# A change to a kernel

A Trainium2 kernel in raw Bass. Each change is traced through the code before it is run; then its result is given, and at the end why.

## The inputs

From the reference program:

~~~python
kernel_name = 'mk_adj_resnorm_d1_adj_r2_a086b0'
_drawn_inputs = setup_inputs
def setup_inputs(seed: int=0):
    np.random.seed(seed)
    _w = jnp.asarray
    def _rec_inputs():
        import jax
        import jax.numpy as jnp
        _gk = jax.random.key(seed)
        x = -0.0005963 + 1.001 * jax.random.normal(jax.random.fold_in(_gk, 1), (2048, 256), jnp.float32)
        _a = jax.random.bernoulli(jax.random.fold_in(_gk, 2), 0.00195312, (2048, 2048))
        _a = jnp.logical_or(_a, jnp.swapaxes(_a, -1, -2))
        _a = jnp.logical_or(_a, jnp.eye(2048, dtype=bool))
        _af = _a.astype(jnp.float32)
        adj = _af
        return (x, adj)
    x, adj = _rec_inputs()
    def _L0_gnn_setup():
        import jax, jax.numpy as jnp
        import numpy as np
        N = 3072
        D_IN = 256
        D_OUT = 256
        DENSITY = 0.005
        key = jax.random.key(seed)
        ks = jax.random.split(key, 12)
        x = jax.random.normal(ks[0], (N, D_IN), dtype=jnp.float32)
        adj_a = (jax.random.uniform(ks[1], (N, N)) < DENSITY).astype(jnp.float32)
        adj_b = (jax.random.uniform(ks[2], (N, N)) < DENSITY).astype(jnp.float32)
        W_sa = jax.random.normal(ks[3], (D_IN, D_OUT), dtype=jnp.float32) * (1.414 / np.sqrt(D_IN + D_OUT))
        a_sa = jax.random.normal(ks[4], (1, 2 * D_OUT), dtype=jnp.float32) * (1.414 / np.sqrt(1 + 2 * D_OUT))
        stdv = 1.0 / np.sqrt(D_OUT)
        W_gcnb = jax.random.uniform(ks[5], (D_IN, D_OUT), minval=-stdv, maxval=stdv, dtype=jnp.float32)
        b_gcnb = jax.random.uniform(ks[6], (D_OUT,), minval=-stdv, maxval=stdv, dtype=jnp.float32)
        s = 1.0 / np.sqrt(2 * D_IN)
        Wa = jax.random.uniform(ks[7], (1, 2 * D_IN), minval=-s, maxval=s, dtype=jnp.float32)
        ba = jax.random.uniform(ks[8], (1,), minval=-s, maxval=s, dtype=jnp.float32)
        Wb = jax.random.uniform(ks[9], (1, 2 * D_IN), minval=-s, maxval=s, dtype=jnp.float32)
        bb = jax.random.uniform(ks[10], (1,), minval=-s, maxval=s, dtype=jnp.float32)
        return {'x': x, 'adj_a': adj_a, 'adj_b': adj_b, 'W_sa': W_sa, 'a_sa': a_sa, 'W_gcnb': W_gcnb, 'b_gcnb': b_gcnb, 'Wa': Wa, 'ba': ba, 'Wb': Wb, 'bb': bb}
    _L0_gnn_all = _L0_gnn_setup()
    _L0_gnn_in = {k: v for k, v in _L0_gnn_all.items() if k in ('W_sa', 'a_sa', 'W_gcnb', 'b_gcnb', 'Wa', 'ba', 'Wb', 'bb')}
    del _L0_gnn_all
    return {'x': x, 'adj': adj, 'L0_gnn_W_sa': _L0_gnn_in['W_sa'], 'L0_gnn_a_sa': _L0_gnn_in['a_sa'], 'L0_gnn_W_gcnb': _L0_gnn_in['W_gcnb'], 'L0_gnn_b_gcnb': _L0_gnn_in['b_gcnb'], 'L0_gnn_Wa': _L0_gnn_in['Wa'], 'L0_gnn_ba': _L0_gnn_in['ba'], 'L0_gnn_Wb': _L0_gnn_in['Wb'], 'L0_gnn_bb': _L0_gnn_in['bb']}
def setup_inputs(seed=0):
    import zlib
    import numpy as np
    out = dict(_drawn_inputs(seed))
    spreads = {}
    factors = {'L0_gnn_a_sa': 2.97, 'L0_gnn_b_gcnb': 8.0, 'L0_gnn_Wa': 2.918}
    for name, (base, spread) in spreads.items():
        noise = np.random.default_rng([zlib.crc32(name.encode()), seed]).standard_normal(out[name].shape)
        drawn = base * np.exp(spread * noise) if base else spread * noise
        out[name] = jnp.asarray(drawn.astype(out[name].dtype))
    for name, factor in factors.items():
        out[name] = (out[name] * factor).astype(out[name].dtype)
    return out
~~~

## The kernel

This version passes the check below. Parts that the changes do not touch are left out, as marked.

~~~python
from contextlib import ExitStack
import concourse.bass as bass
from concourse import mybir
P = 128
ALU = mybir.AluOpType
ACT = mybir.ActivationFunctionType
F32 = mybir.dt.float32
F32R = mybir.dt.float32r
BF16 = mybir.dt.bfloat16
SLOPE = 0.01
EPS_ATTN = 1e-5
EPS_NORM = 1e-5
def gnn_layer(nc, x, adj, W_sa, a_sa, W_gcnb, b_gcnb, Wa, ba, Wb, bb, out):
    N, D = x.shape
    TILES = N // P
    KC = D // P
    QB = 4
    QPT = TILES // QB
    QUADS = TILES * QPT
    GT = 2
    QPG = GT * QPT
    GROUPS = TILES // GT
    ROWS = 4
    ADJ_IN, ADJ_TURNED, ADJ_T = 3, 3, 6
    FULL, E = 2, 4
    PRO = 4
    FIRST = PRO
    LAST = TILES - 1
    WARM = (7, 1, 1, 2)
    PAIRS = TILES // 2
    LINE = 16
    C_LR = D
    C_G = D + LINE
    C_NBR = C_G + D
    C_OWN = C_NBR + 2
    WC = 2 * (D + LINE)
    G_COLS, E_COLS = D + 4, D + 2
    FW = 2 * D + LINE
    LO_PASS = slice(0, D)
    HI_PASS_G = slice(D, 2 * D + 4)
    HI_PASS_E = slice(D, 2 * D + 2)
    FEAT = slice(0, D)
    SMALL_HI = slice(D, D + 2)
    SMALL_LO = slice(D + 2, D + 4)
    SCALE_HI, SCALE_LO = 2 * D, 2 * D + 1
    with ExitStack() as ctx:
        def sb(name, shape, dt=F32):
            return ctx.enter_context(nc.sbuf_tensor(name, shape, dt))
        def psum(name):
            return ctx.enter_context(nc.psum_tensor(name, [P, 512], F32))
        def sem(name):
            return ctx.enter_context(nc.semaphore(name))
        ident = sb("ident", [P, P])
        w_raw = sb("w_raw", [P, KC, WC])
        w_hi = sb("w_hi", [P, KC, WC], F32R)
        w_lo = sb("w_lo", [P, KC, WC], F32R)
        gate_rows = sb("gate_rows", [4 * KC, P])
        a_row = sb("a_row", [1, 2 * D])
        ones_row = sb("ones_row", [1, P])
        bias_row = sb("bias_row", [P, D])
        x_in = sb("x_in", [P, PAIRS, 2, D])
        score_n99 = sb("score_n99", [P, TILES, 2])
        small_g = sb("small_g", [P, TILES, 4])
        node_scale = sb("node_scale", [P, TILES, 1])
        row_eps = sb("row_eps", [P, TILES])
        sl_row = sb("sl_row", [P, N])
        sl_tiles = sb("sl_tiles", [TILES, P])
        sl_dram = nc.dram_tensor("sl_dram", [TILES, P], F32, kind="Internal").ap()
# ... lines 69 to 72 left out
        expo = sb("expo", [P, 2, TILES, GT * P])
        adjT = sb("adjT", [P, ADJ_T, QB * P], F32R)
        e_full = sb("e_full", [P, FULL, QB * P])
        e_hi = sb("e_hi", [P, E, QB * P], F32R)
        e_lo = sb("e_lo", [P, E, QB * P], F32R)
        xT_hi = e_hi[:, 2:4].rearrange("p e (t d) -> p (e t) d", d=D)
        xT_lo = e_lo[:, 2:4].rearrange("p e (t d) -> p (e t) d", d=D)
        row = sb("row", [P, ROWS, D])
        gates = sb("gates", [P, 2, 4])
# ... lines 82 to 86 left out
        tr = [psum(f"tr{i}") for i in range(4)]
        acc_e = [psum(f"acc_e{i}") for i in range(2)]
        acc_g = [psum(f"acc_g{i}") for i in range(2)]
        w_sa_in = sem("w_sa_in")
        a_in = sem("a_in")
        w_gcnb_in = sem("w_gcnb_in")
        gate_rows_in = sem("gate_rows_in")
        biases_in = sem("biases_in")
        x_loaded = [sem(f"x_loaded{i}") for i in range(PAIRS)]
        adj_loaded = [sem(f"adj_loaded{i}") for i in range(ADJ_IN)]
        turned = [sem(f"turned{i}") for i in range(ADJ_TURNED)]
# ... lines 98 to 101 left out
        small_g_ready = sem("small_g_ready")
        gate_cols_tr = sem("gate_cols_tr")
        warm_ready = sem("warm_ready")
        ones_ready = sem("ones_ready")
        a_spread = sem("a_spread")
        score_w = sem("score_w")
        w_sa_hi = sem("w_sa_hi")
        w_sa_lo = sem("w_sa_lo")
        w_gcnb_hi = sem("w_gcnb_hi")
        w_gcnb_lo = sem("w_gcnb_lo")
        small_hi = sem("small_hi")
        score_w_lo = sem("score_w_lo")
        gate_w_lo = sem("gate_w_lo")
        xT_tr = sem("xT_tr")
        xT_hi_ready = sem("xT_hi_ready")
        xT_lo_ready = sem("xT_lo_ready")
        proj_e_done = sem("proj_e_done")
        proj_g_done = sem("proj_g_done")
        node_scale_ready = sem("node_scale_ready")
        h_hi_ready = sem("h_hi_ready")
        h_lo_ready = sem("h_lo_ready")
        scale_col_hi = sem("scale_col_hi")
        scale_col_lo = sem("scale_col_lo")
        y_hi_ready = sem("y_hi_ready")
        y_lo_ready = sem("y_lo_ready")
        sl_tr = sem("sl_tr")
        sl_spread = sem("sl_spread")
# ... lines 129 to 164 left out
        out_rows = out.rearrange("(t p) d -> t p d", p=P)
        LOADED = 16
        BIASES = 3 * LOADED
        SPREAD = 2
        sl_banks = [tr[2], tr[1]]
        block = ctx.enter_context(nc.Block())
        def node_tiles():
            return range(2, TILES - 2)
        @block.sync
        def _(sp):
            nc.sync.dma_start(x_in[:, 0], x_pairs[0]).then_inc(x_loaded[0], 16)
            nc.sync.dma_start(gate_rows[0:2 * KC, :],
                              Wa.rearrange("o (c p) -> (o c) p", p=P)).then_inc(gate_rows_in, 16)
            nc.sync.dma_start(gate_rows[2 * KC:4 * KC, :],
                              Wb.rearrange("o (c p) -> (o c) p", p=P)).then_inc(gate_rows_in, 16)
            nc.sync.dma_start(a_row[:], a_sa).then_inc(a_in, 16)
            for n in range(1, PAIRS):
                nc.sync.dma_start(x_in[:, n], x_pairs[n]).then_inc(x_loaded[n], 16)
            nc.sync.dma_start(bias_row[:], b_gcnb.partition_broadcast(P)).then_inc(biases_in, 16)
            nc.sync.dma_start(gate_bias[:, 0:1], ba.partition_broadcast(P)).then_inc(biases_in, 16)
            nc.sync.dma_start(gate_bias[:, 1:2], bb.partition_broadcast(P)).then_inc(biases_in, 16)
            def turn_adj(t):
                sp.wait_ge(adj_loaded[t % ADJ_IN], LOADED * (t // ADJ_IN + 1))
                if t >= ADJ_TURNED:
                    for parity in range(2):
                        sp.wait_ge(adjT_ready[parity], QPT // 2 * (t - ADJ_TURNED + 1))
                nc.sync.dma_start_transpose(adj_turned[:, t % ADJ_TURNED],
                                            adj_in[:, t % ADJ_IN]).then_inc(turned[t % ADJ_TURNED], 16)
            def store_row(t):
                sp.wait_ge(out_ready, t + 1)
                nc.sync.dma_start(out_rows[t], row[:, t % ROWS]).then_inc(stored[t % ROWS], 16)
            for t in range(2 * ADJ_TURNED):
                turn_adj(t)
            for t in range(TILES):
                store_row(t)
                if t + 2 * ADJ_TURNED < TILES:
                    turn_adj(t + 2 * ADJ_TURNED)
            for s in range(ROWS):
                sp.wait_ge(stored[s], LOADED * (TILES // ROWS))
        @block.gpsimd
        def _(pool):
            nc.gpsimd.memset(ident[:], 0.0).then_inc(ident_zero, 1)
            pool.wait_ge(ident_zero, 1)
            nc.gpsimd.affine_select(out=ident[:], in_=ident[:], compare_op=ALU.not_equal, fill=1.0, base=0,
                                    pattern=[[-1, P]], channel_multiplier=1).then_inc(ident_ready, 1)
            nc.gpsimd.memset(ones_row[:], 1.0).then_inc(ones_ready, 1)
            nc.gpsimd.memset(norm_consts[:, 0:1], EPS_NORM).then_inc(norm_consts_ready, 1)
            nc.gpsimd.memset(norm_consts[:, 1:2], -0.5).then_inc(norm_consts_ready, 1)
            pool.wait_ge(norm_consts_ready, 2)
            def load_adj(t):
                if t >= ADJ_IN:
                    pool.wait_ge(turned[t % ADJ_TURNED], LOADED * (t // ADJ_TURNED))
                nc.gpsimd.dma_start(adj_in[:, t % ADJ_IN], adj_rows[t]).then_inc(adj_loaded[t % ADJ_IN], 16)
            def deviation(t):
                pool.wait_ge(mom_ready, t + 1)
                nc.gpsimd.tensor_tensor(rstd[:, t % 2], moments[:, t % ROWS, 1:2], norm_consts[:, 0:1],
                                        ALU.add).then_inc(var_ready, 1)
                pool.wait_ge(var_ready, t + 1)
                nc.gpsimd.tensor_tensor(rstd[:, t % 2], rstd[:, t % 2], norm_consts[:, 1:2],
                                        ALU.pow).then_inc(rstd_ready, 1)
            def normalise(t):
                deviation(t)
                pool.wait_ge(rstd_ready, t + 1)
                nc.gpsimd.tensor_scalar(row[:, t % ROWS], row[:, t % ROWS], moments[:, t % ROWS, 0:1], rstd[:, t % 2],
                                        ALU.subtract, ALU.mult).then_inc(out_ready, 1)
            pool.wait_ge(w_sa_hi, 1)
            nc.gpsimd.tensor_tensor(w_lo[:, :, 0:D], w_raw[:, :, 0:D], w_hi[:, :, 0:D].bitcast(F32),
                                    ALU.subtract).then_inc(w_sa_lo, 1)
            for t, pair in ((0, 2), (1, 4)):
                pool.wait_ge(x_loaded[pair], LOADED)
                load_adj(t)
            for t in range(2, 2 * ADJ_IN):
                load_adj(t)
            pool.wait_ge(sl_tiles_ready, 1)
            nc.gpsimd.dma_start(sl_dram, sl_tiles[:]).then_inc(sl_in_dram, 16)
            pool.wait_ge(sl_in_dram, LOADED)
            rest = slice(SPREAD * GT * P, N)
            nc.gpsimd.dma_start(sl_row[:, rest],
                                sl_dram.rearrange("t p -> (t p)")[rest].partition_broadcast(P)).then_inc(sl_loaded, 16)
            for t in range(LAST):
                if t + 2 * ADJ_IN < TILES:
                    load_adj(t + 2 * ADJ_IN)
                normalise(t)
            deviation(LAST)
        @block.tensor
        def _(pe):
            def transpose_x(t):
                if t % 2 == 0:
                    pe.wait_ge(x_loaded[t // 2], LOADED)
                if t >= PRO:
                    pe.wait_ge(xT_lo_ready, t - PRO + 1)
                for k in range(KC):
                    last = nc.tensor.transpose(tr[t % PRO][:, k * P:(k + 1) * P],
                                               x_in[:, t // 2, t % 2, k * P:(k + 1) * P], ident[:])
                last.then_inc(xT_tr, 1)
            def project_g(t):
                pe.wait_ge(xT_hi_ready, t + 1)
                if t >= 2:
                    pe.wait_ge(y_lo_ready, t - 1)
                if t == 0:
                    pe.wait_ge(w_gcnb_hi, 1)
                    pe.wait_ge(small_hi, 1)
                multiply_hi(acc_g[t % 2], xT_hi, t, C_G, G_COLS, True)
                pe.wait_ge(xT_lo_ready, t + 1)
                multiply_hi(acc_g[t % 2], xT_lo, t, C_G, G_COLS, False)
                if t == 0:
                    spread_a()
                    pe.wait_ge(w_gcnb_lo, 1)
                    pe.wait_ge(gate_w_lo, 1)
                multiply_lo(acc_g[t % 2], t, C_G, G_COLS).then_inc(proj_g_done, 1)
            def project_e(t):
                if t >= 2:
                    pe.wait_ge(h_lo_ready, t - 1)
                if t == 0:
                    pe.wait_ge(w_sa_hi, 1)
                    pe.wait_ge(small_hi, 2)
                multiply_hi(acc_e[t % 2], xT_hi, t, 0, E_COLS, True)
                multiply_hi(acc_e[t % 2], xT_lo, t, 0, E_COLS, False)
                if t == 0:
                    pe.wait_ge(w_sa_lo, 1)
                    pe.wait_ge(score_w_lo, 1)
                multiply_lo(acc_e[t % 2], t, 0, E_COLS).then_inc(proj_e_done, 1)
            def spread_a():
                pe.wait_ge(a_in, LOADED)
                pe.wait_ge(ones_ready, 1)
                nc.tensor.matmul(acc_e[1][:], ones_row[:], a_row[:], start=True, stop=True).then_inc(a_spread, 1)
            def multiply_hi(ps, xt, t, col, cols, first):
                for k in range(KC):
                    nc.tensor.matmul(ps[:, 0:cols], xt[:, t % PRO, k * P:(k + 1) * P], w_hi[:, k, col:col + cols],
                                     start=(first and k == 0), stop=False)
            def multiply_lo(ps, t, col, cols):
                for k in range(KC):
                    last = nc.tensor.matmul(ps[:, 0:cols], xT_hi[:, t % PRO, k * P:(k + 1) * P],
                                            w_lo[:, k, col:col + cols], start=False, stop=(k == KC - 1))
                return last
            def keep_busy(count):
                for _ in range(count):
                    nc.tensor.matmul(acc_e[0][:], e_hi[:, 0, 0:P], e_hi[:, 0, 0:4 * P], start=True, stop=True)
            pe.wait_ge(warm_ready, 1)
            keep_busy(WARM[0])
            pe.wait_ge(ident_ready, 1)
            transpose_x(0)
            keep_busy(WARM[1])
            transpose_x(1)
            pe.wait_ge(gate_rows_in, 2 * LOADED)
            nc.tensor.transpose(tr[3][:, 0:4 * KC], gate_rows[:], ident[0:4 * KC, 0:4 * KC]).then_inc(gate_cols_tr, 1)
            keep_busy(WARM[2])
            project_g(0)
            project_g(1)
            transpose_x(2)
            transpose_x(3)
            keep_busy(WARM[3])
            project_e(0)
            project_e(1)
            def spread_sl(grp):
                for k in range(GT):
                    last = nc.tensor.transpose(sl_banks[grp][:, k * P:(k + 1) * P],
                                               score_n99[:, GT * grp + k, 0:1].broadcast_to([P, P]), ident[:])
                last.then_inc(sl_tr, 1)
            def node_tile(t):
                if t == FIRST:
                    pe.wait_ge(sl_spread, 1)
                transpose_x(t + 2)
                if t == FIRST - 1:
                    pe.wait_ge(h_lo_ready, GT)
                    spread_sl(0)
                project_g(t)
                project_e(t)
            for t in node_tiles():
                node_tile(t)
# ... lines 335 to 371 left out
            def multiply_e_rest(n):
                q = n % QPT
                for b in range(QB):
                    j = q * QB + b
                    last = nc.tensor.matmul(tr[3][:, 0:D], e_hi[:, n % E, b * P:(b + 1) * P], h[:, j, LO_PASS],
                                            start=(j == 0), stop=(j == TILES - 1))
                return last
            for t in (TILES - 2, LAST):
                project_g(t)
                project_e(t)
            pe.wait_ge(y_lo_ready, LAST)
            pe.wait_ge(nbr_lo_ready, 1)
            for n in range(QPT - 1):
                multiply_adj(n)
            pe.wait_ge(h_lo_ready, TILES)
            nc.tensor.transpose(tr[0][0:TILES, 0:P], score_n99[:, :, 0], ident[:]).then_inc(sl_tiles_tr, 1)
            spread_sl(1)
            pe.wait_ge(y_lo_ready, TILES)
            pe.wait_ge(nbr_lo_ready, 2)
            multiply_adj(QPT - 1)
# ... lines 392 to 400 left out
        def _(act):
            def split_x(t):
                act.wait_ge(xT_tr, t + 1)
                if t >= PRO:
                    act.wait_ge(proj_e_done, t - PRO + 1)
                nc.scalar.copy(xT_hi[:, t % PRO], tr[t % PRO][:, 0:D]).then_inc(xT_hi_ready, 1)
            def scale_node(t):
                act.wait_ge(proj_e_done, t + 1)
                nc.scalar.activation(node_scale[:, t], acc_e[t % 2][:, C_LR + 1:C_LR + 2], ACT.Exp,
                                     scale=-SLOPE).then_inc(node_scale_ready, 1)
            def take_h(t):
                act.wait_ge(node_scale_ready, t + 1)
                nc.scalar.mul(h[:, t, D:2 * D], acc_e[t % 2][:, 0:D], node_scale[:, t, 0:1]).then_inc(h_hi_ready, 1)
            def take_y(t):
                act.wait_ge(proj_g_done, t + 1)
                nc.scalar.copy(y[:, t, D:2 * D + 2], acc_g[t % 2][:, 0:D + 2]).then_inc(y_hi_ready, 1)
            def first_exponential(j):
                act.wait_ge(h_lo_ready, j + 1)
                nc.scalar.activation(expo[:, 0, j], sl_row[:, 0:GT * P], ACT.Exp,
                                     bias=score_n99[:, j, 1:2]).then_inc(expo_ready, 1)
            def node_tile(t):
                if t == FIRST - 1:
                    act.wait_ge(sl_tr, 1)
                    nc.scalar.copy(sl_row[:, 0:GT * P], sl_banks[0][:, 0:GT * P]).then_inc(sl_spread, 1)
                if t == FIRST:
                    act.wait_ge(sl_spread, 1)
                take_y(t)
                split_x(t + 2)
                scale_node(t)
                take_h(t)
                if t >= FIRST:
                    first_exponential(t - FIRST)
            nc.scalar.dma_start(w_raw[:, :, C_G:C_G + D],
                                W_gcnb.rearrange("(k p) d -> p k d", p=P)).then_inc(w_gcnb_in, 16)
            nc.scalar.dma_start(w_raw[:, :, 0:D], W_sa.rearrange("(k p) d -> p k d", p=P)).then_inc(w_sa_in, 16)
            split_x(0)
            act.wait_ge(w_gcnb_in, LOADED)
            nc.scalar.copy(w_hi[:, :, C_G:C_G + D], w_raw[:, :, C_G:C_G + D]).then_inc(w_gcnb_hi, 1)
            split_x(1)
            act.wait_ge(w_sa_in, LOADED)
            nc.scalar.copy(w_hi[:, :, 0:D], w_raw[:, :, 0:D]).then_inc(w_sa_hi, 1)
            for t in range(2):
                take_y(t)
                split_x(t + 2)
            for t in range(2):
                scale_node(t)
                take_h(t)
            for t in node_tiles():
                node_tile(t)
            def exponentiate(grp, part):
                each = TILES // QPG
                for j in range(each * part, each * part + each):
                    last = nc.scalar.activation(expo[:, grp % 2, j], sl_row[:, GT * P * grp:GT * P * (grp + 1)],
                                                ACT.Exp, bias=score_n99[:, j, 1:2])
                last.then_inc(expo_ready, each)
            def copy_adjT(n):
                tile, q = n // QPT, n % QPT
                if q == 0:
                    act.wait_ge(turned[tile % ADJ_TURNED], LOADED * (tile // ADJ_TURNED + 1))
                if n >= ADJ_T:
                    act.wait_ge(adj_mm_done, n - ADJ_T + 1)
                    act.wait_ge(e_ready, n - ADJ_T + 1)
                nc.scalar.copy(adjT[:, n % ADJ_T].rearrange("p (b i) -> p b i", b=QB),
                               adj_turned[:, tile % ADJ_TURNED, q * QB:(q + 1) * QB]).then_inc(adjT_ready[0], 1)
            def round_e(n):
                act.wait_ge(e_ready, n + 1)
                if n >= E:
                    act.wait_ge(mm_done, n - E + 1)
                nc.scalar.copy(e_hi[:, n % E], e_full[:, n % FULL]).then_inc(e_hi_ready, 1)
            def tanh_gates(tile):
                slot = tile % 2
                act.wait_ge(logit_ready, tile + 1)
                nc.scalar.activation(gates[:, slot, 0:2], gates[:, slot, 0:2], ACT.Tanh,
                                     scale=0.5).then_inc(gate_tanh, 1)
            def scale_g(tile):
                slot = tile % 2
                act.wait_ge(gate_ready, tile + 1)
                if tile >= ROWS:
                    act.wait_ge(stored[tile % ROWS], LOADED * (tile // ROWS))
                nc.scalar.mul(row[:, tile % ROWS], acc_g[slot][:, FEAT], gates[:, slot, 1:2]).then_inc(g_scaled, 1)
            def tanh_z(tile):
                act.wait_ge(z_ready, tile + 1)
                r = row[:, tile % ROWS]
                nc.scalar.activation(r, r, ACT.Tanh, scale=0.5).then_inc(z_tanh, 1)
            copy_adjT(0)
            take_y(TILES - 2)
# ... lines 487 to 491 left out
            take_h(LAST)
            nc.scalar.copy(h[:, :, SCALE_HI], node_scale[:, :, 0]).then_inc(scale_col_hi, 1)
            round_e(0)
            for j in range(TILES - 2 - FIRST, TILES - 2):
                first_exponential(j)
            round_e(1)
            for j in range(TILES - 2, TILES):
                first_exponential(j)
            act.wait_ge(sl_tr, 2)
            nc.scalar.copy(sl_row[:, GT * P:2 * GT * P], sl_banks[1][:, 0:GT * P]).then_inc(sl_spread, 1)
            nc.scalar.activation(row_eps[:], score_n99[:, :, 0], ACT.Exp,
                                 scale=-SLOPE / (1.0 - SLOPE)).then_inc(row_scale_exp, 1)
            copy_adjT(4)
            act.wait_ge(sl_spread, 2)
            for n in range(QUADS):
                tile, k = n // QPT, n % QPT
# ... lines 508 to 515 left out
                if n == QPG:
                    act.wait_ge(sl_loaded, LOADED)
                if n + QPG < QUADS:
                    exponentiate(n // QPG + 1, n % QPG)
# ... lines 520 to 525 left out
        def _(dve):
            def split_x(t):
                dve.wait_ge(xT_hi_ready, t + 1)
                nc.vector.tensor_tensor(xT_lo[:, t % PRO], tr[t % PRO][:, 0:D], xT_hi[:, t % PRO].bitcast(F32),
                                        ALU.subtract).then_inc(xT_lo_ready, 1)
            def take_h(t):
                dve.wait_ge(h_hi_ready, t + 1)
                nc.vector.tensor_scalar(score_n99[:, t], acc_e[t % 2][:, C_LR:C_LR + 2], SLOPE - 1.0, None, ALU.mult)
                nc.vector.scalar_tensor_tensor(out=h[:, t, 0:D], in0=acc_e[t % 2][:, 0:D], scalar=node_scale[:, t, 0:1],
                                               in1=h[:, t, D:2 * D].bitcast(F32),
                                               op0=ALU.mult, op1=ALU.subtract).then_inc(h_lo_ready, 1)
            def take_y(t):
                dve.wait_ge(y_hi_ready, t + 1)
                nc.vector.tensor_copy(small_g[:, t], acc_g[t % 2][:, D:D + 4]).then_inc(small_g_ready, 1)
                nc.vector.tensor_tensor(y[:, t, LO_PASS], acc_g[t % 2][:, FEAT], y[:, t, D:2 * D].bitcast(F32),
                                        ALU.subtract).then_inc(y_lo_ready, 1)
            def rest_nbr(first, end):
                dve.wait_ge(small_g_ready, end)
                nc.vector.tensor_tensor(y[:, first:end, 2 * D + 2:2 * D + 4], small_g[:, first:end, 0:2],
                                        y[:, first:end, 2 * D:2 * D + 2].bitcast(F32),
                                        ALU.subtract).then_inc(nbr_lo_ready, 1)
            def node_tile(t):
                take_y(t)
                split_x(t + 2)
                take_h(t)
            nc.vector.memset(e_hi[:, 0].bitcast(F32), 0.0).then_inc(warm_ready, 1)
            split_x(0)
            gate_cols = tr[3][:, 0:4 * KC].rearrange("p (b o k) -> p k o b", b=2, o=2)
# ... lines 554 to 556 left out
            dve.wait_ge(small_hi, 1)
            nc.vector.tensor_tensor(w_lo[:, :, C_NBR:C_NBR + 4].rearrange("p k (o b) -> p k o b", o=2),
                                    gate_cols, gate_w_hi.bitcast(F32), ALU.subtract).then_inc(gate_w_lo, 1)
            dve.wait_ge(w_gcnb_hi, 1)
            nc.vector.tensor_tensor(w_lo[:, :, C_G:C_G + D], w_raw[:, :, C_G:C_G + D],
                                    w_hi[:, :, C_G:C_G + D].bitcast(F32), ALU.subtract).then_inc(w_gcnb_lo, 1)
            split_x(1)
            dve.wait_ge(w_sa_in, LOADED)
            dve.wait_ge(a_spread, 1)
            for k in range(KC):
                for side in range(2):
                    nc.vector.tensor_tensor_reduce(
                        out=e_full[:, k, side * D:(side + 1) * D], in0=w_raw[:, k, 0:D], in1=acc_e[1][:, side * D:(side + 1) * D],
                        scale=1.0, scalar=0.0, op0=ALU.mult, op1=ALU.add,
                        accum_out=w_raw[:, k, C_LR + side:C_LR + side + 1]).then_inc(score_w, 1)
            dve.wait_ge(score_w, 2 * KC)
            nc.vector.tensor_copy(w_hi[:, :, C_LR:C_LR + 2], w_raw[:, :, C_LR:C_LR + 2]).then_inc(small_hi, 1)
            dve.wait_ge(small_hi, 2)
            nc.vector.tensor_tensor(w_lo[:, :, C_LR:C_LR + 2], w_raw[:, :, C_LR:C_LR + 2], w_hi[:, :, C_LR:C_LR + 2].bitcast(F32),
                                    ALU.subtract).then_inc(score_w_lo, 1)
            for t in range(2):
                take_y(t)
                split_x(t + 2)
            for t in range(2):
                take_h(t)
            for t in node_tiles():
                node_tile(t)
            def mask_e(n):
                tile, q, grp = n // QPT, n % QPT, n // QPG
                dve.wait_ge(adjT_ready[n % 2], n // 2 + 1)
                dve.wait_ge(expo_ready, TILES * grp + QB * (q + 1))
                if n >= FULL:
                    dve.wait_ge(e_lo_ready, n - FULL + 1)
                nc.vector.scalar_tensor_tensor(
                    out=e_full[:, n % FULL].rearrange("p (b i) -> p b i", b=QB),
                    in0=adjT[:, n % ADJ_T].bitcast(F32).rearrange("p (b i) -> p b i", b=QB), scalar=0.0,
                    in1=expo[:, grp % 2, q * QB:(q + 1) * QB, (tile % GT) * P:(tile % GT + 1) * P],
                    op0=ALU.not_equal, op1=ALU.min).then_inc(e_ready, 1)
            def copy_adjT(n):
                tile, q = n // QPT, n % QPT
                if q == 1:
                    dve.wait_ge(turned[tile % ADJ_TURNED], LOADED * (tile // ADJ_TURNED + 1))
                if n >= ADJ_T:
                    dve.wait_ge(adj_mm_done, n - ADJ_T + 1)
                nc.vector.tensor_copy(adjT[:, n % ADJ_T].rearrange("p (b i) -> p b i", b=QB),
                                      adj_turned[:, tile % ADJ_TURNED, q * QB:(q + 1) * QB]).then_inc(adjT_ready[1], 1)
            def rest_e(n):
                if n >= E:
                    dve.wait_ge(mm_done, n - E + 1)
                dve.wait_ge(e_hi_ready, n + 1)
                nc.vector.tensor_tensor(e_lo[:, n % E], e_full[:, n % FULL], e_hi[:, n % E].bitcast(F32),
                                        ALU.subtract).then_inc(e_lo_ready, 1)
            def add_logits(tile):
                slot = tile % 2
                dve.wait_ge(adj_mm_done, QPT * (tile + 1))
                nc.vector.tensor_tensor(gates[:, slot, 0:2], acc_g[slot][:, SMALL_LO],
                                        small_g[:, tile, 2:4],
                                        ALU.add).then_inc(logit_part, 1)
                dve.wait_ge(logit_part, tile + 1)
                nc.vector.tensor_tensor(gates[:, slot, 0:2], acc_g[slot][:, SMALL_HI], gates[:, slot, 0:2],
                                        ALU.add).then_inc(logit_ready, 1)
            def make_gates(tile):
                gate = gates[:, tile % 2]
                dve.wait_ge(gate_tanh, tile + 1)
                nc.vector.tensor_scalar(gate[:, 0:2], gate[:, 0:2], 0.5, 0.5, ALU.mult, ALU.add).then_inc(gate_ready, 1)
            def invert_den(tile):
                slot, done = tile % 2, tile + 1
                gate = gates[:, slot]
                dve.wait_ge(mm_done, QPT * (tile + 1))
                nc.vector.tensor_tensor(gate[:, 2:3], acc_e[slot][:, D:D + 1],
                                        row_eps[:, tile:tile + 1], ALU.add).then_inc(den_part, 1)
                dve.wait_ge(den_part, done)
                nc.vector.tensor_tensor(gate[:, 2:3], acc_e[slot][:, D + 1:D + 2], gate[:, 2:3],
                                        ALU.add).then_inc(den_ready, 1)
                dve.wait_ge(den_ready, done)
                nc.vector.reciprocal(gate[:, 2:3], gate[:, 2:3]).then_inc(den_inv_ready, 1)
            def make_attention_coef(tile):
                done, gate = tile + 1, gates[:, tile % 2]
                dve.wait_ge(den_inv_ready, done)
                dve.wait_ge(gate_ready, done)
                nc.vector.tensor_tensor(gate[:, 3:4], gate[:, 2:3], gate[:, 0:1], ALU.mult).then_inc(coef_ready, 1)
            def add_bias(tile):
                slot, done = tile % 2, tile + 1
                dve.wait_ge(g_scaled, done)
                r = row[:, tile % ROWS]
                nc.vector.scalar_tensor_tensor(out=r, in0=bias_row[:], scalar=gates[:, slot, 1:2], in1=r,
                                               op0=ALU.mult, op1=ALU.add).then_inc(bias_added, 1)
            def add_attention(tile, ready):
                slot, done = tile % 2, tile + 1
                dve.wait_ge(coef_ready, done)
                dve.wait_ge(bias_added, done)
                r = row[:, tile % ROWS]
                nc.vector.scalar_tensor_tensor(out=r, in0=acc_e[slot][:, FEAT], scalar=gates[:, slot, 3:4], in1=r,
                                               op0=ALU.mult, op1=ALU.add).then_inc(ready, 1)
            def add_residual(tile):
                slot, done = tile % 2, tile + 1
                r = row[:, tile % ROWS]
                dve.wait_ge(z_tanh, done)
                nc.vector.scalar_tensor_tensor(out=r, in0=r, scalar=0.5, in1=x_in[:, tile // 2, tile % 2],
                                               op0=ALU.mult, op1=ALU.add).then_inc(y_ready, 1)
                dve.wait_ge(y_ready, done)
                nc.vector.bn_stats(stats[:, slot], r).then_inc(stats_ready, 1)
                dve.wait_ge(stats_ready, done)
                nc.vector.bn_aggr(moments[:, tile % ROWS], stats[:, slot]).then_inc(mom_ready, 1)
# ... lines 661 to 719 left out
_INS = ['x', 'adj', 'L0_gnn_W_sa', 'L0_gnn_a_sa', 'L0_gnn_W_gcnb', 'L0_gnn_b_gcnb',
        'L0_gnn_Wa', 'L0_gnn_ba', 'L0_gnn_Wb', 'L0_gnn_bb']
_OUTS = [((2048, 256), 'float32')]
def kernel(**inputs):
# ... lines 724 to 729 left out
    for name in _INS:
        a = _np.ascontiguousarray(inputs[name])
        arrays[f"in_{name}_dram"] = a
        args.append(nc.dram_tensor(f"in_{name}_dram", a.shape, _mybir.dt.from_np(a.dtype), kind="ExternalInput").ap())
    for i, (shape, dtype) in enumerate(_OUTS):
        dt = _mybir.dt.from_np(_np.dtype(dtype))
        args.append(nc.dram_tensor(f"out_{i}_dram", shape, dt, kind="ExternalOutput").ap())
# ... lines 737 to 740 left out
~~~

## The check

Each version is built for the chip and then run in the instruction-level simulator with its race detector on. The run must end, and the outputs must be finite and agree with the reference within bounds. A version can fail by a data race, a semaphore race, a deadlock, NaN or inf, wrong values, a read of memory that it has not written, or a refusal by the build. The simulator fills memory that was never written with NaN and refuses most reads of bytes that still belong to an earlier tile.

## Change 1, to the kernel above

~~~diff
--- before.py
+++ after.py
@@ -25,8 +25,9 @@
     FULL, E = 2, 4
     PRO = 4
     FIRST = PRO
+    HEAD = 4
     LAST = TILES - 1
-    WARM = (7, 1, 1, 2)
+    WARM = (7, 1, 1)
     PAIRS = TILES // 2
     LINE = 16
     C_LR = D
@@ -55,8 +56,6 @@
         w_hi = sb("w_hi", [P, KC, WC], F32R)
         w_lo = sb("w_lo", [P, KC, WC], F32R)
         gate_rows = sb("gate_rows", [4 * KC, P])
-        a_row = sb("a_row", [1, 2 * D])
-        ones_row = sb("ones_row", [1, P])
         bias_row = sb("bias_row", [P, D])
         x_in = sb("x_in", [P, PAIRS, 2, D])
         score_n99 = sb("score_n99", [P, TILES, 2])
@@ -75,6 +74,7 @@
         e_full = sb("e_full", [P, FULL, QB * P])
         e_hi = sb("e_hi", [P, E, QB * P], F32R)
         e_lo = sb("e_lo", [P, E, QB * P], F32R)
+        a_spread = expo[:, 1, 0:2].rearrange("p k i -> p (k i)")
         xT_hi = e_hi[:, 2:4].rearrange("p e (t d) -> p (e t) d", d=D)
         xT_lo = e_lo[:, 2:4].rearrange("p e (t d) -> p (e t) d", d=D)
         row = sb("row", [P, ROWS, D])
@@ -87,10 +87,14 @@
         tr = [psum(f"tr{i}") for i in range(4)]
         acc_e = [psum(f"acc_e{i}") for i in range(2)]
         acc_g = [psum(f"acc_g{i}") for i in range(2)]
+        def bank_g(t):
+            return acc_e[t % 2] if 2 <= t < HEAD else acc_g[t % 2]
+        def bank_e(t):
+            return acc_g[t % 2] if t < 2 else acc_e[t % 2]
         w_sa_in = sem("w_sa_in")
-        a_in = sem("a_in")
         w_gcnb_in = sem("w_gcnb_in")
         gate_rows_in = sem("gate_rows_in")
+        a_in = sem("a_in")
         biases_in = sem("biases_in")
         x_loaded = [sem(f"x_loaded{i}") for i in range(PAIRS)]
         adj_loaded = [sem(f"adj_loaded{i}") for i in range(ADJ_IN)]
@@ -102,8 +106,6 @@
         small_g_ready = sem("small_g_ready")
         gate_cols_tr = sem("gate_cols_tr")
         warm_ready = sem("warm_ready")
-        ones_ready = sem("ones_ready")
-        a_spread = sem("a_spread")
         score_w = sem("score_w")
         w_sa_hi = sem("w_sa_hi")
         w_sa_lo = sem("w_sa_lo")
@@ -165,11 +167,11 @@
         out_rows = out.rearrange("(t p) d -> t p d", p=P)
         LOADED = 16
         BIASES = 3 * LOADED
-        SPREAD = 2
-        sl_banks = [tr[2], tr[1]]
+        SPREAD, SPREAD_AT = 2, HEAD
+        sl_banks = [tr[1], tr[2]]
         block = ctx.enter_context(nc.Block())
         def node_tiles():
-            return range(2, TILES - 2)
+            return range(HEAD, TILES - 2)
         @block.sync
         def _(sp):
             nc.sync.dma_start(x_in[:, 0], x_pairs[0]).then_inc(x_loaded[0], 16)
@@ -177,8 +179,10 @@
                               Wa.rearrange("o (c p) -> (o c) p", p=P)).then_inc(gate_rows_in, 16)
             nc.sync.dma_start(gate_rows[2 * KC:4 * KC, :],
                               Wb.rearrange("o (c p) -> (o c) p", p=P)).then_inc(gate_rows_in, 16)
-            nc.sync.dma_start(a_row[:], a_sa).then_inc(a_in, 16)
+            nc.sync.dma_start(a_spread, a_sa.partition_broadcast(P)).then_inc(a_in, 16)
             for n in range(1, PAIRS):
+                if n >= 2:
+                    sp.wait_ge(x_loaded[n - 2], LOADED)
                 nc.sync.dma_start(x_in[:, n], x_pairs[n]).then_inc(x_loaded[n], 16)
             nc.sync.dma_start(bias_row[:], b_gcnb.partition_broadcast(P)).then_inc(biases_in, 16)
             nc.sync.dma_start(gate_bias[:, 0:1], ba.partition_broadcast(P)).then_inc(biases_in, 16)
@@ -207,7 +211,6 @@
             pool.wait_ge(ident_zero, 1)
             nc.gpsimd.affine_select(out=ident[:], in_=ident[:], compare_op=ALU.not_equal, fill=1.0, base=0,
                                     pattern=[[-1, P]], channel_multiplier=1).then_inc(ident_ready, 1)
-            nc.gpsimd.memset(ones_row[:], 1.0).then_inc(ones_ready, 1)
             nc.gpsimd.memset(norm_consts[:, 0:1], EPS_NORM).then_inc(norm_consts_ready, 1)
             nc.gpsimd.memset(norm_consts[:, 1:2], -0.5).then_inc(norm_consts_ready, 1)
             pool.wait_ge(norm_consts_ready, 2)
@@ -227,6 +230,9 @@
                 pool.wait_ge(rstd_ready, t + 1)
                 nc.gpsimd.tensor_scalar(row[:, t % ROWS], row[:, t % ROWS], moments[:, t % ROWS, 0:1], rstd[:, t % 2],
                                         ALU.subtract, ALU.mult).then_inc(out_ready, 1)
+            pool.wait_ge(w_gcnb_hi, 1)
+            nc.gpsimd.tensor_tensor(w_lo[:, :, C_G:C_G + D], w_raw[:, :, C_G:C_G + D],
+                                    w_hi[:, :, C_G:C_G + D].bitcast(F32), ALU.subtract).then_inc(w_gcnb_lo, 1)
             pool.wait_ge(w_sa_hi, 1)
             nc.gpsimd.tensor_tensor(w_lo[:, :, 0:D], w_raw[:, :, 0:D], w_hi[:, :, 0:D].bitcast(F32),
                                     ALU.subtract).then_inc(w_sa_lo, 1)
@@ -253,41 +259,46 @@
                     pe.wait_ge(x_loaded[t // 2], LOADED)
                 if t >= PRO:
                     pe.wait_ge(xT_lo_ready, t - PRO + 1)
+                if t == SPREAD_AT + 5:
+                    pe.wait_ge(sl_spread, 1)
                 for k in range(KC):
                     last = nc.tensor.transpose(tr[t % PRO][:, k * P:(k + 1) * P],
                                                x_in[:, t // 2, t % 2, k * P:(k + 1) * P], ident[:])
                 last.then_inc(xT_tr, 1)
             def project_g(t):
+                begin_g(t)
+                end_g(t)
+            def begin_g(t):
                 pe.wait_ge(xT_hi_ready, t + 1)
-                if t >= 2:
+                if HEAD <= t < HEAD + 2:
+                    pe.wait_ge(h_lo_ready, t - HEAD + 1)
+                if t >= HEAD:
                     pe.wait_ge(y_lo_ready, t - 1)
                 if t == 0:
                     pe.wait_ge(w_gcnb_hi, 1)
                     pe.wait_ge(small_hi, 1)
-                multiply_hi(acc_g[t % 2], xT_hi, t, C_G, G_COLS, True)
+                multiply_hi(bank_g(t), xT_hi, t, C_G, G_COLS, True)
                 pe.wait_ge(xT_lo_ready, t + 1)
-                multiply_hi(acc_g[t % 2], xT_lo, t, C_G, G_COLS, False)
+                multiply_hi(bank_g(t), xT_lo, t, C_G, G_COLS, False)
+            def end_g(t):
                 if t == 0:
-                    spread_a()
                     pe.wait_ge(w_gcnb_lo, 1)
                     pe.wait_ge(gate_w_lo, 1)
-                multiply_lo(acc_g[t % 2], t, C_G, G_COLS).then_inc(proj_g_done, 1)
+                multiply_lo(bank_g(t), t, C_G, G_COLS).then_inc(proj_g_done, 1)
             def project_e(t):
-                if t >= 2:
+                if t < HEAD:
+                    pe.wait_ge(y_lo_ready, t + 1)
+                else:
                     pe.wait_ge(h_lo_ready, t - 1)
                 if t == 0:
                     pe.wait_ge(w_sa_hi, 1)
                     pe.wait_ge(small_hi, 2)
-                multiply_hi(acc_e[t % 2], xT_hi, t, 0, E_COLS, True)
-                multiply_hi(acc_e[t % 2], xT_lo, t, 0, E_COLS, False)
+                multiply_hi(bank_e(t), xT_hi, t, 0, E_COLS, True)
+                multiply_hi(bank_e(t), xT_lo, t, 0, E_COLS, False)
                 if t == 0:
                     pe.wait_ge(w_sa_lo, 1)
                     pe.wait_ge(score_w_lo, 1)
-                multiply_lo(acc_e[t % 2], t, 0, E_COLS).then_inc(proj_e_done, 1)
-            def spread_a():
-                pe.wait_ge(a_in, LOADED)
-                pe.wait_ge(ones_ready, 1)
-                nc.tensor.matmul(acc_e[1][:], ones_row[:], a_row[:], start=True, stop=True).then_inc(a_spread, 1)
+                multiply_lo(bank_e(t), t, 0, E_COLS).then_inc(proj_e_done, 1)
             def multiply_hi(ps, xt, t, col, cols, first):
                 for k in range(KC):
                     nc.tensor.matmul(ps[:, 0:cols], xt[:, t % PRO, k * P:(k + 1) * P], w_hi[:, k, col:col + cols],
@@ -299,7 +310,7 @@
                 return last
             def keep_busy(count):
                 for _ in range(count):
-                    nc.tensor.matmul(acc_e[0][:], e_hi[:, 0, 0:P], e_hi[:, 0, 0:4 * P], start=True, stop=True)
+                    nc.tensor.matmul(acc_g[1][:], e_hi[:, 0, 0:P], e_hi[:, 0, 0:4 * P], start=True, stop=True)
             pe.wait_ge(warm_ready, 1)
             keep_busy(WARM[0])
             pe.wait_ge(ident_ready, 1)
@@ -309,26 +320,33 @@
             pe.wait_ge(gate_rows_in, 2 * LOADED)
             nc.tensor.transpose(tr[3][:, 0:4 * KC], gate_rows[:], ident[0:4 * KC, 0:4 * KC]).then_inc(gate_cols_tr, 1)
             keep_busy(WARM[2])
-            project_g(0)
-            project_g(1)
+            begin_g(0)
+            begin_g(1)
             transpose_x(2)
+            end_g(0)
+            pe.wait_ge(gate_w_lo, 1)
             transpose_x(3)
-            keep_busy(WARM[3])
+            end_g(1)
+            project_g(2)
+            project_g(3)
             project_e(0)
+            transpose_x(4)
             project_e(1)
+            transpose_x(5)
+            project_e(2)
+            project_e(3)
             def spread_sl(grp):
                 for k in range(GT):
                     last = nc.tensor.transpose(sl_banks[grp][:, k * P:(k + 1) * P],
                                                score_n99[:, GT * grp + k, 0:1].broadcast_to([P, P]), ident[:])
                 last.then_inc(sl_tr, 1)
             def node_tile(t):
-                if t == FIRST:
-                    pe.wait_ge(sl_spread, 1)
                 transpose_x(t + 2)
-                if t == FIRST - 1:
+                project_g(t)
+                if t == SPREAD_AT:
                     pe.wait_ge(h_lo_ready, GT)
+                    pe.wait_ge(xT_lo_ready, t + 2)
                     spread_sl(0)
-                project_g(t)
                 project_e(t)
             for t in node_tiles():
                 node_tile(t)
@@ -406,30 +424,30 @@
                 nc.scalar.copy(xT_hi[:, t % PRO], tr[t % PRO][:, 0:D]).then_inc(xT_hi_ready, 1)
             def scale_node(t):
                 act.wait_ge(proj_e_done, t + 1)
-                nc.scalar.activation(node_scale[:, t], acc_e[t % 2][:, C_LR + 1:C_LR + 2], ACT.Exp,
+                nc.scalar.activation(node_scale[:, t], bank_e(t)[:, C_LR + 1:C_LR + 2], ACT.Exp,
                                      scale=-SLOPE).then_inc(node_scale_ready, 1)
             def take_h(t):
                 act.wait_ge(node_scale_ready, t + 1)
-                nc.scalar.mul(h[:, t, D:2 * D], acc_e[t % 2][:, 0:D], node_scale[:, t, 0:1]).then_inc(h_hi_ready, 1)
+                nc.scalar.mul(h[:, t, D:2 * D], bank_e(t)[:, 0:D], node_scale[:, t, 0:1]).then_inc(h_hi_ready, 1)
             def take_y(t):
                 act.wait_ge(proj_g_done, t + 1)
-                nc.scalar.copy(y[:, t, D:2 * D + 2], acc_g[t % 2][:, 0:D + 2]).then_inc(y_hi_ready, 1)
+                nc.scalar.copy(y[:, t, D:2 * D + 2], bank_g(t)[:, 0:D + 2]).then_inc(y_hi_ready, 1)
             def first_exponential(j):
                 act.wait_ge(h_lo_ready, j + 1)
                 nc.scalar.activation(expo[:, 0, j], sl_row[:, 0:GT * P], ACT.Exp,
                                      bias=score_n99[:, j, 1:2]).then_inc(expo_ready, 1)
             def node_tile(t):
-                if t == FIRST - 1:
-                    act.wait_ge(sl_tr, 1)
-                    nc.scalar.copy(sl_row[:, 0:GT * P], sl_banks[0][:, 0:GT * P]).then_inc(sl_spread, 1)
-                if t == FIRST:
+                if t == SPREAD_AT + 1:
                     act.wait_ge(sl_spread, 1)
                 take_y(t)
                 split_x(t + 2)
+                if t == SPREAD_AT:
+                    act.wait_ge(sl_tr, 1)
+                    nc.scalar.copy(sl_row[:, 0:GT * P], sl_banks[0][:, 0:GT * P]).then_inc(sl_spread, 1)
                 scale_node(t)
                 take_h(t)
-                if t >= FIRST:
-                    first_exponential(t - FIRST)
+                if t > SPREAD_AT:
+                    first_exponential(t - SPREAD_AT - 1)
             nc.scalar.dma_start(w_raw[:, :, C_G:C_G + D],
                                 W_gcnb.rearrange("(k p) d -> p k d", p=P)).then_inc(w_gcnb_in, 16)
             nc.scalar.dma_start(w_raw[:, :, 0:D], W_sa.rearrange("(k p) d -> p k d", p=P)).then_inc(w_sa_in, 16)
@@ -439,10 +457,19 @@
             split_x(1)
             act.wait_ge(w_sa_in, LOADED)
             nc.scalar.copy(w_hi[:, :, 0:D], w_raw[:, :, 0:D]).then_inc(w_sa_hi, 1)
-            for t in range(2):
-                take_y(t)
-                split_x(t + 2)
-            for t in range(2):
+            split_x(2)
+            take_y(0)
+            split_x(3)
+            take_y(1)
+            take_y(2)
+            take_y(3)
+            scale_node(0)
+            take_h(0)
+            split_x(4)
+            scale_node(1)
+            take_h(1)
+            split_x(5)
+            for t in range(2, HEAD):
                 scale_node(t)
                 take_h(t)
             for t in node_tiles():
@@ -492,7 +519,7 @@
             take_h(LAST)
             nc.scalar.copy(h[:, :, SCALE_HI], node_scale[:, :, 0]).then_inc(scale_col_hi, 1)
             round_e(0)
-            for j in range(TILES - 2 - FIRST, TILES - 2):
+            for j in range(TILES - 3 - SPREAD_AT, TILES - 2):
                 first_exponential(j)
             round_e(1)
             for j in range(TILES - 2, TILES):
@@ -530,14 +557,14 @@
                                         ALU.subtract).then_inc(xT_lo_ready, 1)
             def take_h(t):
                 dve.wait_ge(h_hi_ready, t + 1)
-                nc.vector.tensor_scalar(score_n99[:, t], acc_e[t % 2][:, C_LR:C_LR + 2], SLOPE - 1.0, None, ALU.mult)
-                nc.vector.scalar_tensor_tensor(out=h[:, t, 0:D], in0=acc_e[t % 2][:, 0:D], scalar=node_scale[:, t, 0:1],
+                nc.vector.tensor_scalar(score_n99[:, t], bank_e(t)[:, C_LR:C_LR + 2], SLOPE - 1.0, None, ALU.mult)
+                nc.vector.scalar_tensor_tensor(out=h[:, t, 0:D], in0=bank_e(t)[:, 0:D], scalar=node_scale[:, t, 0:1],
                                                in1=h[:, t, D:2 * D].bitcast(F32),
                                                op0=ALU.mult, op1=ALU.subtract).then_inc(h_lo_ready, 1)
             def take_y(t):
                 dve.wait_ge(y_hi_ready, t + 1)
-                nc.vector.tensor_copy(small_g[:, t], acc_g[t % 2][:, D:D + 4]).then_inc(small_g_ready, 1)
-                nc.vector.tensor_tensor(y[:, t, LO_PASS], acc_g[t % 2][:, FEAT], y[:, t, D:2 * D].bitcast(F32),
+                nc.vector.tensor_copy(small_g[:, t], bank_g(t)[:, D:D + 4]).then_inc(small_g_ready, 1)
+                nc.vector.tensor_tensor(y[:, t, LO_PASS], bank_g(t)[:, FEAT], y[:, t, D:2 * D].bitcast(F32),
                                         ALU.subtract).then_inc(y_lo_ready, 1)
             def rest_nbr(first, end):
                 dve.wait_ge(small_g_ready, end)
@@ -557,27 +584,32 @@
             dve.wait_ge(small_hi, 1)
             nc.vector.tensor_tensor(w_lo[:, :, C_NBR:C_NBR + 4].rearrange("p k (o b) -> p k o b", o=2),
                                     gate_cols, gate_w_hi.bitcast(F32), ALU.subtract).then_inc(gate_w_lo, 1)
-            dve.wait_ge(w_gcnb_hi, 1)
-            nc.vector.tensor_tensor(w_lo[:, :, C_G:C_G + D], w_raw[:, :, C_G:C_G + D],
-                                    w_hi[:, :, C_G:C_G + D].bitcast(F32), ALU.subtract).then_inc(w_gcnb_lo, 1)
             split_x(1)
+            def multiply_a(k, side):
+                nc.vector.tensor_tensor_reduce(
+                    out=e_full[:, k, side * D:(side + 1) * D], in0=w_raw[:, k, 0:D],
+                    in1=a_spread[:, side * D:(side + 1) * D], scale=1.0, scalar=0.0, op0=ALU.mult, op1=ALU.add,
+                    accum_out=w_raw[:, k, C_LR + side:C_LR + side + 1]).then_inc(score_w, 1)
             dve.wait_ge(w_sa_in, LOADED)
-            dve.wait_ge(a_spread, 1)
-            for k in range(KC):
-                for side in range(2):
-                    nc.vector.tensor_tensor_reduce(
-                        out=e_full[:, k, side * D:(side + 1) * D], in0=w_raw[:, k, 0:D], in1=acc_e[1][:, side * D:(side + 1) * D],
-                        scale=1.0, scalar=0.0, op0=ALU.mult, op1=ALU.add,
-                        accum_out=w_raw[:, k, C_LR + side:C_LR + side + 1]).then_inc(score_w, 1)
+            dve.wait_ge(a_in, LOADED)
+            multiply_a(0, 0)
+            multiply_a(0, 1)
+            split_x(2)
+            multiply_a(1, 0)
+            multiply_a(1, 1)
+            split_x(3)
             dve.wait_ge(score_w, 2 * KC)
             nc.vector.tensor_copy(w_hi[:, :, C_LR:C_LR + 2], w_raw[:, :, C_LR:C_LR + 2]).then_inc(small_hi, 1)
             dve.wait_ge(small_hi, 2)
-            nc.vector.tensor_tensor(w_lo[:, :, C_LR:C_LR + 2], w_raw[:, :, C_LR:C_LR + 2], w_hi[:, :, C_LR:C_LR + 2].bitcast(F32),
-                                    ALU.subtract).then_inc(score_w_lo, 1)
-            for t in range(2):
+            nc.vector.tensor_tensor(w_lo[:, :, C_LR:C_LR + 2], w_raw[:, :, C_LR:C_LR + 2],
+                                    w_hi[:, :, C_LR:C_LR + 2].bitcast(F32), ALU.subtract).then_inc(score_w_lo, 1)
+            for t in range(HEAD):
                 take_y(t)
-                split_x(t + 2)
-            for t in range(2):
+            take_h(0)
+            split_x(4)
+            take_h(1)
+            split_x(5)
+            for t in range(2, HEAD):
                 take_h(t)
             for t in node_tiles():
                 node_tile(t)
~~~

### Trace

1. The hunks, in order.
   - Constants: `HEAD = 4`; `WARM` loses its fourth entry.
   - `a_row` and `ones_row` go. `a_spread` becomes a view of `expo[:, 1, 0:2]`, 512 fp32 per partition.
   - `bank_g` and `bank_e`: g(2), g(3) go to `acc_e`; e(0), e(1) go to `acc_g`.
   - Semaphores `ones_ready` and `a_spread` go.
   - `SPREAD_AT = 4`; `sl_banks` is swapped to `[tr[1], tr[2]]`; `node_tiles` starts at 4.
   - SP: the broadcast DMA to `a_spread`, and waits on `x_loaded[n - 2]`.
   - Pool: the ones memset goes; `w_gcnb_lo` arrives.
   - PE: begin/end split, new waits, `keep_busy` on `acc_g[1]`, a longer prologue, `spread_sl(0)` moved.
   - ACT and DVE: matching prologues, bank names and exponential indices.

2. Sizes: N=2048, D=256, TILES=16, KC=2, PAIRS=8, QPT=4. `a_spread` is [P, 2, 256] viewed as [P, 512], adjacent in memory. `a_sa` is (1, 512). Does `a_sa.partition_broadcast(P)` fit a two-dim destination? The printed uses of the method take one-dim sources. If it only prepends a dim, the source is [P, 1, 512] with equal element count. The Trainium skill does not say how the builder treats that; this remains a small build risk.

3. Who writes and reads those bytes? SP writes them once and increments `a_in` to 16; DVE does `dve.wait_ge(a_in, LOADED)` before `multiply_a(0, 0)`. `expo[:, 1]` is next written by `exponentiate` for group 1, after ACT has waited on `e_ready`, which DVE raises well after `score_w` reached 4 and was waited for. The reuse is ordered. Both inputs of the reduce are SBUF starting at partition 0, so no quadrant mismatch.

4. `w_gcnb_lo` on Pool: three SBUF operands, legal. `pool.wait_ge(w_gcnb_hi, 1)` follows ACT's copy, itself after `w_gcnb_in`. DVE writes only `C_NBR` columns of `w_lo`, which are disjoint. PE waits for both parts in `end_g(0)`. The removed DVE wait on `w_gcnb_hi` belonged to the moved instruction alone.

5. SP: n=2 waits `x_loaded[0]`, n=7 waits `x_loaded[5]`; each has one DMA raising it to 16, issued earlier on the same queue. No circle.

6. Prologue, run by hand for deadlock. PE: T0, T1, the gate transpose, begin_g(0), begin_g(1), which need `xT_lo_ready` 2. DVE reaches split_x(1) needing only gate columns and ACT's split. Then T2, end_g(0), T3, end_g(1). DVE's split_x(2) needs `xT_hi_ready` 3: ACT's split_x(2) follows `w_sa_hi` and T2. Next ACT take_y(0) needs `proj_g_done` 1, met by Pool's `w_gcnb_lo` and DVE's earlier `gate_w_lo`. ACT split_x(3) needs T3, which needs only `gate_w_lo`. DVE then gets split_x(3), `small_hi` 2 and `score_w_lo`. g(2), g(3) need `xT_lo_ready` 3 and 4: reached. ACT take_y(1..3) and DVE take_y(0..3) follow.

7. project_e(0) needs `y_lo_ready` 1, `small_hi` 2, `w_sa_lo` and `score_w_lo`: all earlier on the other queues. T4 needs `xT_lo_ready` 1. ACT scale_node(0), take_h(0), split_x(4) need `proj_e_done` 1 and `xT_tr` 5; DVE take_h(0), split_x(4) follow. e(1), T5 likewise. e(2), e(3) need `y_lo_ready` 3, 4. No cycle.

8. Is the gate data in `tr[3]` overwritten early by T3? `pe.wait_ge(gate_w_lo, 1)` stands before `transpose_x(3)`, and DVE's earlier read feeds `small_hi` 1, which DVE awaited before `gate_w_lo`. Closed.

9. xT slots. split_x(4) rewrites slot 0 after `proj_e_done` 1. The Trainium skill's TensorE page says MATMULs complete in program order, so all of PE's slot-0 readers are finished, g(0) included. DVE's low part follows `xT_hi_ready` 5. split_x(6) needs `proj_e_done` 3. The same rule covers the rest.

10. PSUM banks.
   - `acc_g[0]`: g(0), then e(0) after `y_lo_ready` 1, then g(4) after `h_lo_ready` 1.
   - `acc_g[1]`: keep_busy and g(1) in PE order, e(1) after `y_lo_ready` 2, g(5) after `h_lo_ready` 2.
   - `acc_e[0]`: g(2) on a fresh bank, e(2) after `y_lo_ready` 3, e(4) after `h_lo_ready` 3.
   - `acc_e[1]`: g(3), e(3) after 4, e(5) after `h_lo_ready` 4.
   - g(6) needs `y_lo_ready` 5, i.e. take_y(4), restoring the steady rule.

   `y_lo_ready` follows ACT's `y_hi_ready`, and `h_lo_ready` follows ACT's `h_hi_ready`, so both readers are covered. ACT's reads of e(1) use `bank_e(1)`, DVE's likewise.

11. Do interleaved groups clear one another's written bits? begin_g(0) and begin_g(1) sit in different banks, with T2 in a third. The Trainium skill's PSUM page limits `first_mm` clearing to the output's bank. Closed; each group starts with k == 0 of its hi pass.

12. `spread_sl(0)` now writes `tr[1]`. T5 was there; `pe.wait_ge(xT_lo_ready, 6)` means split_x(5) is over on both engines. Scores 0 and 1 are ready at `h_lo_ready` 2. The next writer of `tr[1]` is T9, with `t == SPREAD_AT + 5` waiting `sl_spread` 1. ACT copies after split_x(6) in tile 4, before scale_node(4), and PE reaches the spread before e(4): no circle.

13. Exponentials: tiles 5..13 give j=0..8, then `range(9, 14)`, then 14 and 15: sixteen in all. Before `round_e(0)` nine are issued; `mask_e(0)` needs 4, `mask_e(1)` 8. By `round_e(1)` fourteen are out. `sl_spread` 1 is awaited in tile 5.

14. `spread_sl(1)` now uses `tr[2]`. T14 was its last printed user, and project_g(14) waited `xT_lo_ready` 15 earlier on PE. ACT copies through `sl_banks[1]`, so the name follows. `multiply_adj`, lines 335 to 371 and 392 to 400 are left out; whether they name `tr[1]` or `tr[2]` outright is not visible.

15. Forecast: no fault follows from the printed lines. The riskiest new accesses are g(4) and g(5) over the banks e(0) and e(1) occupied, closed by `pe.wait_ge(h_lo_ready, t - HEAD + 1)`. The residue is the broadcast's shape and the unseen use of the `tr` banks. A pass is expected.

Verdict before the run: it passes the check (chance of passing: 80 in 100).

### Result

The version passed the check. It also gave the right result on a Trainium2 chip.

## Why change 1 passed

A near version failed with a data race:

~~~text
RaceCondition: Single-core race (core 0)
WRITE(score_n99) without proper synchronization with prior op READ(score_n99) which is PE instruction #73, but this WRITE is only synchronized with PE instructions through #48.
Prior Instruction I-414 :  PE Matmult out=[dt.float32@tr2_set:[[512, 128], [1, 128]]] in=[dt.float32@ident_set:[[128, 128], [1, 128]], dt.float32@score_n99_set:[[32, 128], [0, 128]]] start_tensor_calc=True stop_tensor_calc=True is_transpose=True tile_size=(128, 128) tile_position=(0, 0) 
[cut]
~~~

From that version to this one:

~~~diff
--- before.py
+++ after.py
@@ -169,5 +169,5 @@
         BIASES = 3 * LOADED
         SPREAD, SPREAD_AT = 2, HEAD
-        sl_banks = [tr[2], tr[1]]
+        sl_banks = [tr[1], tr[2]]
         block = ctx.enter_context(nc.Block())
         def node_tiles():
@@ -260,4 +260,6 @@
                 if t >= PRO:
                     pe.wait_ge(xT_lo_ready, t - PRO + 1)
+                if t == SPREAD_AT + 5:
+                    pe.wait_ge(sl_spread, 1)
                 for k in range(KC):
                     last = nc.tensor.transpose(tr[t % PRO][:, k * P:(k + 1) * P],
@@ -340,10 +342,10 @@
                 last.then_inc(sl_tr, 1)
             def node_tile(t):
-                if t == SPREAD_AT + 1:
-                    pe.wait_ge(sl_spread, 1)
                 transpose_x(t + 2)
+                project_g(t)
                 if t == SPREAD_AT:
+                    pe.wait_ge(h_lo_ready, GT)
+                    pe.wait_ge(xT_lo_ready, t + 2)
                     spread_sl(0)
-                project_g(t)
                 project_e(t)
             for t in node_tiles():
@@ -436,11 +438,11 @@
                                      bias=score_n99[:, j, 1:2]).then_inc(expo_ready, 1)
             def node_tile(t):
-                if t == SPREAD_AT:
-                    act.wait_ge(sl_tr, 1)
-                    nc.scalar.copy(sl_row[:, 0:GT * P], sl_banks[0][:, 0:GT * P]).then_inc(sl_spread, 1)
                 if t == SPREAD_AT + 1:
                     act.wait_ge(sl_spread, 1)
                 take_y(t)
                 split_x(t + 2)
+                if t == SPREAD_AT:
+                    act.wait_ge(sl_tr, 1)
+                    nc.scalar.copy(sl_row[:, 0:GT * P], sl_banks[0][:, 0:GT * P]).then_inc(sl_spread, 1)
                 scale_node(t)
                 take_h(t)
~~~

The riskiest place is `spread_sl(0)`, now issued in tile 4: its transposes read `score_n99` tiles 0 and 1, which DVE's `take_h` writes. `pe.wait_ge(h_lo_ready, GT)` orders this: `h_lo_ready` reaches 2 only after `take_h(1)`, and DVE is in order with the increment on the later instruction.

The near version lacks that wait; `spread_sl(0)` follows `transpose_x(2+4)` directly, and the PE has met no `h_lo_ready` wait by then. Counting PE matmuls and transposes from one, the last of `project_e(0)` is #48 and the first of `spread_sl(0)` is #73. So the unordered write is `take_h(0)`: through `proj_e_done` it is ordered after #48 only, while #73 reads the same tile. The message names the buffer; the count names the pair.

The same hunks close another overlap. There `sl_banks[0]` was `tr[2]`, where `transpose_x(6)` had just written, before `split_x(6)`; that damage was not run to a report. Now `tr[1]` is used, after `pe.wait_ge(xT_lo_ready, t + 2)`, that is 6, so `split_x(5)` is over.

The deciding rule, that engines need a semaphore between a write and a read, is in the Trainium skill's overview page; the message says only that this pair is without proper synchronization.

The trace in hindsight. The forecast was right; step 12 decided it, citing scores "ready at `h_lo_ready` 2" and the freed `tr[1]`.
Step 4 is false in "DVE writes only `C_NBR` columns of `w_lo`": DVE also writes `C_LR:C_LR + 2`, still disjoint from `C_G`.
Step 6 is false in "T3, which needs only `gate_w_lo`": T3 also stands behind `end_g(0)`, which waits `w_gcnb_lo`; no cycle results.
Step 8's claim that DVE's read "feeds `small_hi` 1" rests on left-out lines, and step 14 leaves the unseen `tr` uses open. The pass settles for this version step 2's doubt over the broadcast's shape, and the checker found no fault in the unseen bank uses.

To carry over. When a cross-engine read is moved, find a wait on its own queue, ahead of it, that covers the producer's last write; a wait in the next call comes too late. Check also which tile last used the destination PSUM bank.
